# A change to a kernel

A Trainium2 kernel in raw Bass. Each change is traced through the code before it is run; then its result is given, and at the end why.

## The inputs

The reference program's inputs, by name, type and shape:

~~~text
r_dense_features: float32 [2048, 128]
ids: int32 [2048, 26]
tbl_0: float32 [12500, 128]
tbl_1: float32 [1000, 128]
tbl_2: float32 [12500, 128]
tbl_3: float32 [1000, 128]
tbl_4: float32 [125000, 128]
tbl_5: float32 [1000, 128]
tbl_6: float32 [1000, 128]
tbl_7: float32 [1000, 128]
tbl_8: float32 [1000, 128]
tbl_9: float32 [1000, 128]
tbl_10: float32 [12500, 128]
tbl_11: float32 [1000, 128]
tbl_12: float32 [12500, 128]
tbl_13: float32 [1000, 128]
tbl_14: float32 [12500, 128]
tbl_15: float32 [1250, 128]
tbl_16: float32 [1250, 128]
tbl_17: float32 [12500, 128]
tbl_18: float32 [1250, 128]
tbl_19: float32 [1000, 128]
tbl_20: float32 [12500, 128]
tbl_21: float32 [1000, 128]
tbl_22: float32 [12500, 128]
tbl_23: float32 [1250, 128]
tbl_24: float32 [12500, 128]
tbl_25: float32 [1000, 128]
W_top1: float32 [607, 512]
b_top1: float32 [512]
W_top2: float32 [512, 256]
b_top2: float32 [256]
W_top3: float32 [256, 1]
~~~

## The kernel

This version passes the check below.

~~~python
from contextlib import ExitStack
import concourse.bass as bass
from concourse import mybir
F32 = mybir.dt.float32
F32R = mybir.dt.float32r
I32 = mybir.dt.int32
ALU = mybir.AluOpType
ACT = mybir.ActivationFunctionType
P = 128
QUAD = 32
PER = P // QUAD
TILES = 2
BANK = 512
NUM_TABLES = 26
SELECTED = [3, 5, 7, 9, 11, 13, 6, 8]
def runs(features):
    out, i = [], 0
    while i < len(features):
        step = features[i + 1] - features[i] if i + 1 < len(features) else 1
        n = 1
        while i + n < len(features) and features[i + n] - features[i + n - 1] == step:
            n += 1
        out.append((i, features[i], step, n))
        i += n
    return out
def dlrm_kernel(nc: bass.Bass, dense, ids, selected_ids, tables, W1, b1, W2, b2, W3, out):
    B, D = dense.shape
    NT = len(tables)
    F = NT + 1
    H1, H2 = W1.shape[1], W2.shape[1]
    PAIRS = F * (F - 1) // 2
    MACRO = TILES * P
    NM = B // MACRO
    KC = next(k for k in range(1, 9) if PAIRS % k == 0 and PAIRS // k <= P)
    KP = PAIRS // KC
    N1, N2 = H1 // P, H2 // P
    GROUPS = MACRO // PER
    first_pair = [f * F - f * (f + 1) // 2 for f in range(F)]
    assert D == P and F <= QUAD and MACRO <= BANK and (N1, N2) == (4, 2)
    NS = len(SELECTED)
    SROWS = tables[SELECTED[0]].shape[0]
    VC = 8
    VK = SROWS // VC
    assert all(tables[f].shape[0] == SROWS for f in SELECTED) and VK * VC == SROWS and VK <= P
    HALF = VC // 2
    ID_PARTS = [range(0, (NS + 1) // 2), range((NS + 1) // 2, NS)]
    HOTS = 2
    RAWS = P * QUAD // (VC * D)
    PARTS = ("hi", "lo")
    selected_features = [f + 1 for f in SELECTED]
    gathered_features = [f for f in range(F) if f not in selected_features]
    assert gathered_features[0] == 0
    quads = [gathered_features[i:i + 4] for i in range(0, len(gathered_features), 4)]
    if NS % 2:
        feature_groups = [quads, quads[:-1] + [quads[-1][:2], quads[-1][2:]]]
    else:
        feature_groups = [quads, quads]
    UNIT_BANKS = 2
    PER_BANK = 4
    UNIT = UNIT_BANKS * PER_BANK
    UNITS = P // PER // UNIT
    SW = PER * F
    def x_order(ahead):
        def group(t, g0, g1=None):
            return [("rows", t, g) for g in range(len(feature_groups[t]))[g0:g1]]
        def table(*js):
            return [("table", j) for j in js if j < NS and ahead]
        return (group(0, 0, 2) + table(0) + group(0, 2, 4) + table(1) + group(0, 4) + table(2)
                + group(1, 0, 4) + table(3) + group(1, 4) + table(4, 5, 6, 7))
    X_USES = len(x_order(True))
    assert X_USES % 2 == 0
    def x_base(m):
        return m * X_USES + NS
    def x_use(m, *step):
        if isinstance(m, int) and m < 0:
            return X_USES - NS + step[1]
        return x_order(not isinstance(m, int) or m < NM - 1).index(step)
    def x_last(m, t):
        return x_use(m, "rows", t, len(feature_groups[t]) - 1)
    assert F % 2 == 1 and 2 * GROUPS == P
    pair_banks = [list(range(f, min(f + 8, F - 1), 2)) for f in range(0, F - 1, 8)]
    Q_CHUNK = len(pair_banks)
    Q_H1 = Q_CHUNK + KC
    Q_H2 = Q_H1 + N1
    Q_Y = Q_H2 + N2
    T_USES = Q_Y + 1
    assert T_USES % 2 == 0
    with ExitStack() as ctx:
        def sb(name, shape, dt=F32):
            return ctx.enter_context(nc.sbuf_tensor(name, shape, dt))
        def ps(name, shape):
            return ctx.enter_context(nc.psum_tensor(name, shape, F32))
        def sem(name):
            return ctx.enter_context(nc.semaphore(name))
        ident = sb("ident", [P, P])
        ids_sb = sb("ids_sb", [P, B // P, NT], I32)
        idx = [sb(f"idx{t}", [P, NT], I32) for t in range(TILES)]
        rows = [sb(f"rows{t}", [P, len(gathered_features), D]) for t in range(TILES)]
        x = [sb(f"x{t}", [D, P, QUAD]) for t in range(TILES)]
        dense_new = sb("dense_new", [D, PER, GROUPS])
        dense_t = [sb(f"dense_t_{part}", [D, PER, GROUPS], F32R) for part in PARTS]
        gram = sb("gram", [P, F, GROUPS])
        pairs = sb("pairs", [GROUPS, PER, PAIRS])
        pairs_t = sb("pairs_t", [KP, 2, KC, MACRO], F32R)
        w1d = [sb(f"w1d_{part}", [P, H1], F32R) for part in PARTS]
        w1p = [sb(f"w1p_{part}", [KP, KC, H1], F32R) for part in PARTS]
        w2 = [sb(f"w2_{part}", [P, N1, H2], F32R) for part in PARTS]
        w3 = sb("w3", [P, N2])
        bias1 = sb("bias1", [P, N1])
        bias2 = sb("bias2", [P, N2])
        h1_new = sb("h1_new", [P, 2, MACRO])
        h1 = sb("h1", [P, 2, N1, MACRO], F32R)
        h2 = sb("h2", [P, N2, MACRO])
        y = sb("y", [GROUPS, NM, PER])
        table_hi = [sb(f"table_hi{j}", [VK, VC, D], F32R) for j in range(NS)]
        table_lo = [sb(f"table_lo{j}", [VK, VC, D], F32R) for j in range(NS)]
        x_flat = x[1][:].rearrange("d b f -> d (b f)")
        RAW = VC * D
        table_raw = [x_flat[0:VK, i * RAW:(i + 1) * RAW].rearrange("k (c d) -> k c d", c=VC) for i in range(RAWS)]
        w2_raw = x_flat[:, 0:N1 * H2].rearrange("p (c n) -> p c n", c=N1)
        w1p_raw = x_flat[0:KP, RAW:RAW + KC * H1].rearrange("k (c n) -> k c n", c=KC)
        w1a_raw = h1_new[:].rearrange("p a b -> p (a b)")
        w1b_raw = h2[:].rearrange("p c b -> p (c b)")
        assert NS >= RAWS >= 3 and N1 * H2 <= RAW and KC * H1 <= 2 * RAW and 2 * MACRO == H1 == N2 * MACRO
        row_i = sb("row_i", [P, VC], I32)
        row_f = sb("row_f", [P, VC])
        ids_all = sb("ids_all", [P, NS, MACRO], I32)
        hot = [sb(f"hot{i}", [VK, VC, MACRO], F32R) for i in range(HOTS)]
        picked = sb("picked", [D, NS, MACRO])
        x_ps = [ps(f"x_ps{i}", [P, 4, P]) for i in range(2)]
        gram_ps = [ps(f"gram_ps{i}", [P, UNIT_BANKS, BANK]) for i in range(2)]
        tail_ps = [ps(f"tail_ps{i}", [P, BANK]) for i in range(2)]
        ids_loaded = sem("ids_loaded")
        dense_loaded = [sem(f"dense_loaded{t}") for t in range(TILES)]
        weights_loaded = sem("weights_loaded")
        raw_loaded = [sem(f"raw_loaded{i}") for i in range(RAWS)]
        hi_ready = sem("hi_ready")
        lo_ready = sem("lo_ready")
        ids_all_loaded = [sem(f"ids_all_loaded{h}") for h in range(2)]
        iota_ready = sem("iota_ready")
        rows_ready = sem("rows_ready")
        ident_ready = sem("ident_ready")
        pads_ready = sem("pads_ready")
        w_summed = sem("w_summed")
        w_hi_ready = [sem("w_hi_ready_act"), sem("w_hi_ready_dve")]
        w_lo_ready = sem("w_lo_ready")
        idx_ready = sem("idx_ready")
        gathers_begun = sem("gathers_begun")
        gathered = [[sem(f"gathered{t}_{g}") for g in range(len(feature_groups[t]))] for t in range(TILES)]
        hot_ready = sem("hot_ready")
        x_filled = sem("x_filled")
        x_moved = [sem(f"x_moved{i}") for i in range(2)]
        joined = [sem(f"joined{t}") for t in range(TILES)]
        dense_hi_kept = sem("dense_hi_kept")
        dense_kept = sem("dense_kept")
        pairs_hi_moved = sem("pairs_hi_moved")
        h1_moved = sem("h1_moved")
        h1_split = sem("h1_split")
        gram_filled = sem("gram_filled")
        gram_moved = [sem("gram_moved_act"), sem("gram_moved_dve")]
        tail_begun = sem("tail_begun")
        tail_filled = sem("tail_filled")
        tail_moved = [sem(f"tail_moved{i}") for i in range(2)]
        stored = sem("stored")
        def wait(eng, s, value):
            if not isinstance(value, int) or value > 0:
                eng.wait_ge(s, value)
        block = ctx.enter_context(nc.Block())
        @block.sync
        def _(sp):
            def load_dense(m, t):
                sp.dma_start(rows[t][:, 0, :], dense[bass.ds((m * TILES + t) * P, P), :]).then_inc(dense_loaded[t], 16)
            def load_ids_all(m, h):
                js = slice(ID_PARTS[h][0], ID_PARTS[h][-1] + 1)
                src = selected_ids[js, bass.ds(m * MACRO, MACRO)]
                sp.dma_start(ids_all[:, js, :], src.partition_broadcast(P)).then_inc(ids_all_loaded[h], 16)
            sp.dma_start(ids_sb[:], ids.rearrange("(t p) f -> p t f", p=P)).then_inc(ids_loaded, 16)
            load_ids_all(0, 0)
            for j in range(NS):
                if j >= RAWS:
                    sp.wait_ge(hi_ready, j - RAWS + 1)
                    sp.wait_ge(lo_ready, j - RAWS + 1)
                src = tables[SELECTED[j]].rearrange("(k c) d -> k c d", c=VC)
                sp.dma_start(table_raw[j % RAWS], src).then_inc(raw_loaded[j % RAWS], 16)
                if j == 0:
                    load_ids_all(0, 1)
                elif j <= TILES:
                    load_dense(0, j - 1)
            sp.dma_start(w1a_raw, W1[0:D, :]).then_inc(weights_loaded, 16)
            sp.dma_start(w1b_raw, W1[D + PAIRS:, :]).then_inc(weights_loaded, 16)
            sp.dma_start(w3[:], W3.rearrange("(c p) o -> p (c o)", p=P),
                         allow_slow_non_contiguous=True).then_inc(weights_loaded, 16)
            sp.dma_start(bias1[:], b1.rearrange("(c p) -> p c", p=P),
                         allow_slow_non_contiguous=True).then_inc(weights_loaded, 16)
            sp.dma_start(bias2[:], b2.rearrange("(c p) -> p c", p=P),
                         allow_slow_non_contiguous=True).then_inc(weights_loaded, 16)
            for n, (raw, src) in enumerate(((w2_raw, W2.rearrange("(c p) n -> p c n", p=P)),
                                            (w1p_raw, W1[D:D + PAIRS, :].rearrange("(c k) n -> k c n", k=KP)))):
                taken = max(j for j in range(NS) if j % RAWS in ((0,), (1, 2))[n]) + 1
                sp.wait_ge(hi_ready, taken)
                sp.wait_ge(lo_ready, taken)
                sp.dma_start(raw, src).then_inc(weights_loaded, 16)
            with sp.Fori(1, NM) as m:
                for h in range(2):
                    sp.wait_ge(hot_ready, (m - 1) * (2 * NS) + 2 * (ID_PARTS[h][-1] + 1))
                    load_ids_all(m, h)
                for t in range(TILES):
                    sp.wait_ge(x_filled, x_base(m - 1) + x_last(m - 1, t) + 1)
                    load_dense(m, t)
            sp.wait_ge(tail_moved[Q_Y % 2], 1 + T_USES // 2 * NM)
            sp.dma_start(out.rearrange("(m g s) o -> g m (s o)", m=NM, s=PER), y[:]).then_inc(stored, 16)
            sp.wait_ge(stored, 16)
        @block.gpsimd
        def _(pool):
            def gather(m, t):
                tile = m * TILES + t
                pool.tensor_copy(idx[t][:], ids_sb[:, tile, :]).then_inc(idx_ready, 1)
                pool.wait_ge(idx_ready, tile + 1)
                pool.sem_inc(gathers_begun, 1)
                i = 0
                for g, features in enumerate(feature_groups[t]):
                    for f in features:
                        if f > 0:
                            pool.indirect_dma_start(
                                out=rows[t][:, i, :], out_offset=None, in_=tables[f - 1],
                                in_offset=bass.IndirectOffsetOnAxis(ap=idx[t][:, f - 1:f], axis=0),
                            ).then_inc(gathered[t][g], 16)
                        i += 1
            pool.iota(row_i[:], pattern=[[1, VC]], base=0, channel_multiplier=VC).then_inc(iota_ready, 1)
            pool.memset(ident[:], 0.0).then_inc(ident_ready, 1)
            pool.wait_ge(ident_ready, 1)
            pool.affine_select(out=ident[:], in_=ident[:], compare_op=ALU.not_equal, fill=1.0, base=0,
                               pattern=[[-1, P]], channel_multiplier=1).then_inc(ident_ready, 1)
            pool.wait_ge(ids_loaded, 16)
            for t in range(TILES):
                gather(0, t)
            with pool.Fori(1, NM) as m:
                for t in range(TILES):
                    pool.wait_ge(x_filled, x_base(m - 1) + x_last(m - 1, t) + 1)
                    gather(m, t)
        @block.tensor
        def _(pe):
            def x_bank(m, k):
                n = x_base(m) // 2 + k // 2
                wait(pe, x_moved[k % 2], n)
                return x_ps[k % 2]
            def transposes(m, t, g0, g1):
                for g in range(g0, g1):
                    features = feature_groups[t][g]
                    pe.wait_ge(gathered[t][g], (m + 1) * 16 * sum(f > 0 for f in features))
                    if features[0] == 0:
                        pe.wait_ge(dense_loaded[t], (m + 1) * 16)
                    bank = x_bank(m, x_use(m, "rows", t, g))
                    for j, f in enumerate(features):
                        last = pe.transpose(bank[:, j, :], rows[t][:, gathered_features.index(f), :], ident[:])
                    last.then_inc(x_filled, 1)
            def select(m, j):
                if j >= NS:
                    return
                if isinstance(m, int) and m < 0:
                    pe.wait_ge(hi_ready, j + 1)
                    pe.wait_ge(lo_ready, j + 1)
                bank = x_bank(m, x_use(m, "table", j))[:].rearrange("p a b -> p (a b)")[:, 0:MACRO]
                for c in range(VC):
                    if c % HALF == 0:
                        pe.wait_ge(hot_ready, (m + 1) * (2 * NS) + (2 * j + c // HALF + 1))
                    for part in (table_hi, table_lo):
                        last = pe.matmul(bank, part[j][:, c, :], hot[j % HOTS][:, c, :],
                                         start=(c == 0 and part is table_hi),
                                         stop=(c == VC - 1 and part is table_lo))
                last.then_inc(x_filled, 1)
            def gram_products(m, t, u):
                if u == 0:
                    if isinstance(m, int) and m == 0:
                        pe.wait_ge(pads_ready, t + 1)
                    for i in range(2):
                        pe.wait_ge(x_moved[i], x_base(m) // 2 + (x_last(m, t) + 2 - i) // 2)
                    pe.wait_ge(joined[t], m + 1)
                k = t * UNITS + u
                for e in range(2):
                    wait(pe, gram_moved[e], m * (TILES * UNITS) + (k - 1))
                for i in range(UNIT):
                    a = PER * (u * UNIT + i)
                    last = pe.matmul(
                        gram_ps[k % 2][:, i // PER_BANK, (i % PER_BANK) * SW:(i % PER_BANK + 1) * SW],
                        x[t][:, a:a + PER, :], x[t][:, a:a + PER, 0:F], start=True, stop=True)
                last.then_inc(gram_filled, 1)
            def tail_bank(m, q):
                pe.wait_ge(tail_moved[q % 2], m * (T_USES // 2) + (q // 2 + 1))
                return tail_ps[q % 2]
            def tail_ready(m, q):
                pe.wait_ge(tail_moved[0], m * (T_USES // 2) + ((q + 1) // 2 + 1))
                pe.wait_ge(tail_moved[1], m * (T_USES // 2) + (q // 2 + 1))
            def pair_transposes(m, q0, q1):
                if q0 == 0:
                    for e in range(2):
                        pe.wait_ge(gram_moved[e], (m + 1) * (TILES * UNITS))
                for q in range(q0, q1):
                    bank = tail_bank(m, q)
                    for j, f in enumerate(pair_banks[q]):
                        last = pe.transpose(bank[:, j * P:(j + 1) * P],
                                            gram[:, f:f + 2, :].rearrange("p f g -> p (f g)"), ident[:])
                    last.then_inc(tail_filled, 1)
            def chunk_transposes(m, c0, c1):
                if c0 == 0:
                    tail_ready(m, Q_CHUNK)
                for c in range(c0, c1):
                    bank = tail_bank(m, Q_CHUNK + c)
                    pe.sem_inc(tail_begun, 1)
                    for s in range(PER):
                        last = pe.transpose(bank[0:KP, s * GROUPS:(s + 1) * GROUPS],
                                            pairs[:, s, c * KP:(c + 1) * KP], ident[0:GROUPS, 0:GROUPS])
                    last.then_inc(tail_filled, 1)
            def product(bank, operands):
                steps = [(w[a], v[b]) for w, v in operands for a, b in ((0, 0), (0, 1), (1, 0))]
                for i, (w, v) in enumerate(steps):
                    last = pe.matmul(bank, w, v, start=(i == 0), stop=(i == len(steps) - 1))
                last.then_inc(tail_filled, 1)
            def layer1(m, n):
                if n == 0:
                    tail_ready(m, Q_H1)
                    pe.wait_ge(dense_kept, m + 1)
                bank = tail_bank(m, Q_H1 + n)[:, 0:MACRO]
                cols = slice(n * P, (n + 1) * P)
                operands = [([w[:, cols] for w in w1d], [v[:].rearrange("p s g -> p (s g)") for v in dense_t])]
                operands += [([w[:, c, cols] for w in w1p], [pairs_t[:, i, c, :] for i in range(2)])
                             for c in range(KC)]
                product(bank, operands)
            def layer2(m, n):
                if n == 0:
                    pe.wait_ge(h1_split, 1 + (m + 1) * N1)
                bank = tail_bank(m, Q_H2 + n)[:, 0:MACRO]
                cols = slice(n * P, (n + 1) * P)
                product(bank, [([w[:, c, cols] for w in w2], [h1[:, i, c, :] for i in range(2)])
                               for c in range(N1)])
            def layer3(m):
                tail_ready(m, Q_Y)
                bank = tail_bank(m, Q_Y)
                for s in range(PER):
                    for c in range(N2):
                        last = pe.matmul(bank[0:GROUPS, s:s + 1], h2[:, c, s * GROUPS:(s + 1) * GROUPS],
                                         w3[:, c:c + 1], start=(c == 0), stop=(c == N2 - 1))
                last.then_inc(tail_filled, 1)
            def macro_tile(m, before, ahead):
                transposes(m, 0, 0, 2)
                if before:
                    pair_transposes(m - 1, 0, 2)
                if ahead:
                    select(m, 0)
                transposes(m, 0, 2, 4)
                if before:
                    pair_transposes(m - 1, 2, Q_CHUNK)
                if ahead:
                    select(m, 1)
                transposes(m, 0, 4, len(feature_groups[0]))
                if before:
                    chunk_transposes(m - 1, 0, 2)
                if ahead:
                    select(m, 2)
                gram_products(m, 0, 0)
                if before:
                    chunk_transposes(m - 1, 2, KC)
                for u in range(1, UNITS):
                    transposes(m, 1, u - 1, u)
                    gram_products(m, 0, u)
                    if before:
                        layer1(m - 1, u - 1)
                transposes(m, 1, UNITS - 1, UNITS)
                if ahead:
                    select(m, 3)
                if before:
                    layer1(m - 1, N1 - 1)
                transposes(m, 1, UNITS, len(feature_groups[1]))
                if ahead:
                    select(m, 4)
                if before:
                    layer2(m - 1, 0)
                gram_products(m, 1, 0)
                if before:
                    layer2(m - 1, 1)
                gram_products(m, 1, 1)
                if ahead:
                    select(m, 5)
                if before:
                    layer3(m - 1)
                gram_products(m, 1, 2)
                if ahead:
                    select(m, 6)
                gram_products(m, 1, 3)
                if ahead:
                    select(m, 7)
            for j in range(NS):
                select(-1, j)
            pe.wait_ge(ident_ready, 2)
            macro_tile(0, False, True)
            pe.wait_ge(w_lo_ready, 3)
            with pe.Fori(1, NM - 1) as m:
                macro_tile(m, True, True)
            macro_tile(NM - 1, True, False)
            pair_transposes(NM - 1, 0, Q_CHUNK)
            chunk_transposes(NM - 1, 0, KC)
            for n in range(N1):
                layer1(NM - 1, n)
            for n in range(N2):
                layer2(NM - 1, n)
            layer3(NM - 1)
        def gram_quadrants(copy, e, k):
            for s in (2 * e, 2 * e + 1):
                rows_s = slice(QUAD * s, QUAD * (s + 1))
                src = gram_ps[k % 2][rows_s, :, 0:PER_BANK * SW]
                src = src.rearrange("p b (i s f) -> p b i s f", s=PER, f=F)[:, :, :, s, :]
                dst = gram[rows_s, :, k * UNIT:(k + 1) * UNIT]
                last = copy(dst.rearrange("p f (b i) -> p b i f", b=UNIT_BANKS), src)
            return last
        def pair_columns(copy, q):
            for j, f0 in enumerate(pair_banks[q]):
                for i in range(2):
                    f = f0 + i
                    block_f = tail_ps[q % 2][i * GROUPS:(i + 1) * GROUPS, j * P:(j + 1) * P]
                    n = F - 1 - f
                    last = copy(pairs[:, :, first_pair[f]:first_pair[f] + n],
                                block_f.rearrange("p (s f) -> p s f", f=QUAD)[:, :, f + 1:F])
            return last
        @block.scalar
        def _(act):
            def copy(dst, src):
                return act.activation(dst, src, ACT.Copy)
            def transposes(m, t, g0, g1):
                for g in range(g0, g1):
                    features = feature_groups[t][g]
                    k = x_use(m, "rows", t, g)
                    act.wait_ge(x_filled, x_base(m) + (k + 1))
                    if g == 0:
                        wait(act, dense_kept, m)
                        copy(dense_new[:, :, t * QUAD:(t + 1) * QUAD],
                             x_ps[k % 2][:, 0, :].rearrange("p (g s) -> p s g", s=PER))
                    for i, f, step, n in runs(features):
                        last = copy(x[t][:, :, f:f + (n - 1) * step + 1:step],
                                    x_ps[k % 2][:, i:i + n, :].rearrange("p f b -> p b f"))
                    last.then_inc(x_moved[k % 2], 1)
            def select(m, j):
                if j >= NS:
                    return
                if not (isinstance(m, int) and m < 0):
                    act.wait_ge(joined[1], m + 1)
                k = x_use(m, "table", j)
                act.wait_ge(x_filled, x_base(m) + (k + 1))
                src = x_ps[k % 2][:].rearrange("p a b -> p (a b)")[:, 0:MACRO]
                copy(picked[:, j, :], src).then_inc(x_moved[k % 2], 1)
            def join(m, t):
                wait(act, gram_filled, (m - 1) * (TILES * UNITS) + (t + 1) * UNITS)
                for i in range(2):
                    act.wait_ge(x_moved[i], x_base(m) // 2)
                for i, f, step, n in runs(selected_features):
                    last = copy(x[t][:, :, f:f + (n - 1) * step + 1:step],
                                picked[:, i:i + n, t * P:(t + 1) * P].rearrange("p f b -> p b f"))
                last.then_inc(joined[t], 1)
            def keep_dense(m):
                for t in range(TILES):
                    k = x_use(m, "rows", t, 0)
                    act.wait_ge(x_moved[k % 2], x_base(m) // 2 + (k // 2 + 1))
                copy(dense_t[0][:], dense_new[:]).then_inc(dense_hi_kept, 1)
            def gram_products(m, t, u):
                k = t * UNITS + u
                act.wait_ge(gram_filled, m * (TILES * UNITS) + (k + 1))
                gram_quadrants(copy, 0, k).then_inc(gram_moved[0], 1)
            def pair_transposes(m, q):
                act.wait_ge(tail_filled, m * T_USES + (q + 1))
                pair_columns(copy, q).then_inc(tail_moved[0], 1)
            def chunk_transposes(m, c0, c1):
                for c in range(c0, c1):
                    q = Q_CHUNK + c
                    act.wait_ge(tail_filled, m * T_USES + (q + 1))
                    copy(pairs_t[:, 0, c, :], tail_ps[q % 2][0:KP, 0:MACRO]).then_inc(pairs_hi_moved, 1)
            def layer1(m, n):
                q = Q_H1 + n
                act.wait_ge(tail_filled, m * T_USES + (q + 1))
                act.wait_ge(h1_split, m * N1 + n)
                src = tail_ps[q % 2][:, 0:MACRO]
                act.activation(h1_new[:, n % 2, :], src, ACT.Relu, bias=bias1[:, n:n + 1]).then_inc(h1_moved, 1)
                act.activation(h1[:, 0, n, :], src, ACT.Relu, bias=bias1[:, n:n + 1]).then_inc(tail_moved[q % 2], 1)
            def layer2(m, n):
                q = Q_H2 + n
                act.wait_ge(tail_filled, m * T_USES + (q + 1))
                act.activation(h2[:, n, :], tail_ps[q % 2][:, 0:MACRO], ACT.Relu,
                               bias=bias2[:, n:n + 1]).then_inc(tail_moved[q % 2], 1)
            def layer3(m):
                act.wait_ge(tail_filled, m * T_USES + (Q_Y + 1))
                copy(y[:, m, :], tail_ps[Q_Y % 2][0:GROUPS, 0:PER]).then_inc(tail_moved[Q_Y % 2], 1)
            def macro_tile(m, before, ahead):
                transposes(m, 0, 0, 2)
                if before:
                    pair_transposes(m - 1, 0)
                join(m, 0)
                if not before:
                    act.wait_ge(lo_ready, NS)
                    act.wait_ge(w_lo_ready, 3)
                join(m, 1)
                if ahead:
                    select(m, 0)
                transposes(m, 0, 2, 4)
                if before:
                    pair_transposes(m - 1, 2)
                if ahead:
                    select(m, 1)
                transposes(m, 0, 4, len(feature_groups[0]))
                if before:
                    chunk_transposes(m - 1, 0, 2)
                if ahead:
                    select(m, 2)
                gram_products(m, 0, 0)
                if before:
                    chunk_transposes(m - 1, 2, KC)
                for u in range(1, UNITS):
                    transposes(m, 1, u - 1, u)
                    gram_products(m, 0, u)
                    if before:
                        layer1(m - 1, u - 1)
                transposes(m, 1, UNITS - 1, UNITS)
                if ahead:
                    select(m, 3)
                if before:
                    layer1(m - 1, N1 - 1)
                keep_dense(m)
                transposes(m, 1, UNITS, len(feature_groups[1]))
                if ahead:
                    select(m, 4)
                if before:
                    layer2(m - 1, 0)
                gram_products(m, 1, 0)
                if before:
                    layer2(m - 1, 1)
                gram_products(m, 1, 1)
                if ahead:
                    select(m, 5)
                if before:
                    layer3(m - 1)
                gram_products(m, 1, 2)
                if ahead:
                    select(m, 6)
                gram_products(m, 1, 3)
                if ahead:
                    select(m, 7)
            act.nop().then_inc(tail_moved[0], 1)
            for j in range(NS):
                act.wait_ge(raw_loaded[j % RAWS], 16 * (j // RAWS + 1))
                copy(table_hi[j][:], table_raw[j % RAWS]).then_inc(hi_ready, 1)
                if j > 0:
                    select(-1, j - 1)
            select(-1, NS - 1)
            act.wait_ge(weights_loaded, 16 * 7)
            copy(w1p[0][:], w1p_raw)
            copy(w2[0][:], w2_raw).then_inc(w_hi_ready[0], 1)
            macro_tile(0, False, True)
            with act.Fori(1, NM - 1) as m:
                macro_tile(m, True, True)
            macro_tile(NM - 1, True, False)
            for q in range(0, Q_CHUNK, 2):
                pair_transposes(NM - 1, q)
            chunk_transposes(NM - 1, 0, KC)
            for n in range(N1):
                layer1(NM - 1, n)
            for n in range(N2):
                layer2(NM - 1, n)
            layer3(NM - 1)
        @block.vector
        def _(dve):
            def copy(dst, src):
                return dve.tensor_copy(dst, src)
            def low_part(lo, whole, hi):
                return dve.tensor_tensor(lo, whole, hi.bitcast(F32), ALU.subtract)
            def selected(m, j):
                if isinstance(m, int) and m == 0:
                    return j + 1
                return x_base(m - 1) + (x_use(m - 1, "table", j) + 1)
            def build_hot(m, j, c0=0, c1=VC):
                if j >= NS:
                    return
                if c0 == 0:
                    dve.wait_ge(ids_all_loaded[0 if j in ID_PARTS[0] else 1], (m + 1) * 16)
                    if j >= HOTS:
                        dve.wait_ge(x_filled, selected(m, j - HOTS))
                    elif not (isinstance(m, int) and m == 0):
                        dve.wait_ge(x_filled, selected(m - 1, NS - HOTS + j))
                for c in range(c0, c1):
                    last = dve.tensor_scalar(hot[j % HOTS][:, c, :], ids_all[0:VK, j, :],
                                             row_f[0:VK, c:c + 1], None, ALU.is_equal)
                    if c % HALF == HALF - 1:
                        last.then_inc(hot_ready, 1)
            def keep_dense(m):
                dve.wait_ge(dense_hi_kept, m + 1)
                low_part(dense_t[1][:], dense_new[:], dense_t[0][:]).then_inc(dense_kept, 1)
            def gram_products(m, k):
                dve.wait_ge(gram_filled, m * (TILES * UNITS) + (k + 1))
                gram_quadrants(copy, 1, k).then_inc(gram_moved[1], 1)
            def pair_transposes(m, q):
                dve.wait_ge(tail_filled, m * T_USES + (q + 1))
                pair_columns(copy, q).then_inc(tail_moved[1], 1)
            def chunk_transposes(m, c0, c1):
                for c in range(c0, c1):
                    q = Q_CHUNK + c
                    dve.wait_ge(pairs_hi_moved, m * KC + (c + 1))
                    low_part(pairs_t[:, 1, c, :], tail_ps[q % 2][0:KP, 0:MACRO],
                             pairs_t[:, 0, c, :]).then_inc(tail_moved[q % 2], 1)
            def layer1(m, n):
                dve.wait_ge(h1_moved, m * N1 + (n + 1))
                dve.wait_ge(tail_moved[(Q_H1 + n) % 2], m * (T_USES // 2) + ((Q_H1 + n) // 2 + 2))
                low_part(h1[:, 1, n, :], h1_new[:, n % 2, :], h1[:, 0, n, :]).then_inc(h1_split, 1)
            def macro_tile(m, before, ahead):
                hots = build_hot if ahead else lambda *a: None
                if not before:
                    split_weights()
                hots(m + 1, 0)
                if before:
                    pair_transposes(m - 1, 1)
                hots(m + 1, 1)
                if before:
                    pair_transposes(m - 1, 3)
                hots(m + 1, 2, 0, HALF)
                if before:
                    chunk_transposes(m - 1, 0, 2)
                hots(m + 1, 2, HALF, VC)
                gram_products(m, 0)
                if before:
                    chunk_transposes(m - 1, 2, KC)
                gram_products(m, 1)
                if before:
                    layer1(m - 1, 0)
                hots(m + 1, 3, 0, HALF)
                gram_products(m, 2)
                if before:
                    layer1(m - 1, 1)
                hots(m + 1, 3, HALF, VC)
                gram_products(m, 3)
                if before:
                    layer1(m - 1, 2)
                hots(m + 1, 4)
                if before:
                    layer1(m - 1, 3)
                keep_dense(m)
                hots(m + 1, 5, 0, HALF)
                gram_products(m, UNITS)
                hots(m + 1, 5, HALF, VC)
                hots(m + 1, 6, 0, HALF)
                gram_products(m, UNITS + 1)
                hots(m + 1, 6, HALF, VC)
                gram_products(m, UNITS + 2)
                hots(m + 1, 7)
                gram_products(m, UNITS + 3)
            def split_weights():
                dve.wait_ge(weights_loaded, 16 * 7)
                dve.tensor_tensor(w1a_raw, w1a_raw, w1b_raw, ALU.add).then_inc(w_summed, 1)
                dve.wait_ge(w_summed, 1)
                copy(w1d[0][:], w1a_raw).then_inc(w_hi_ready[1], 1)
                dve.wait_ge(w_hi_ready[0], 1)
                low_part(w1p[1][:], w1p_raw, w1p[0][:]).then_inc(w_lo_ready, 1)
                low_part(w2[1][:], w2_raw, w2[0][:]).then_inc(w_lo_ready, 1)
                dve.wait_ge(w_hi_ready[1], 1)
                low_part(w1d[1][:], w1a_raw, w1d[0][:]).then_inc(w_lo_ready, 1)
                dve.wait_ge(lo_ready, NS)
                dve.wait_ge(w_lo_ready, 3)
                dve.memset(x[1][:, :, F:QUAD], 0.0).then_inc(pads_ready, 1)
            dve.nop().then_inc(tail_moved[1], 1)
            dve.nop().then_inc(h1_split, 1)
            dve.memset(x[0][:, :, F:QUAD], 0.0).then_inc(pads_ready, 1)
            dve.wait_ge(iota_ready, 1)
            copy(row_f[:], row_i[:]).then_inc(rows_ready, 1)
            dve.wait_ge(rows_ready, 1)
            for j in range(NS):
                build_hot(0, j)
                dve.wait_ge(hi_ready, j + 1)
                low_part(table_lo[j][:], table_raw[j % RAWS], table_hi[j][:]).then_inc(lo_ready, 1)
            macro_tile(0, False, True)
            with dve.Fori(1, NM - 1) as m:
                macro_tile(m, True, True)
            macro_tile(NM - 1, True, False)
            for q in range(1, Q_CHUNK, 2):
                pair_transposes(NM - 1, q)
            chunk_transposes(NM - 1, 0, KC)
            for n in range(N1):
                layer1(NM - 1, n)
_INS = (["r_dense_features", "ids"] + [f"tbl_{f}" for f in range(NUM_TABLES)]
        + ["W_top1", "b_top1", "W_top2", "b_top2", "W_top3"])
def kernel(**inputs):
    import numpy as _np
    import concourse.bacc as _bacc
    from concourse import mybir as _mybir
    from concourse.bass_utils import run_bass_kernel_spmd as _run
    nc = _bacc.Bacc("TRN2", target_bir_lowering=False, num_devices=1)
    given = {name: _np.ascontiguousarray(inputs[name]) for name in _INS}
    given["selected_ids"] = _np.ascontiguousarray(given["ids"].T[SELECTED])
    arrays, aps = {}, {}
    for name, a in given.items():
        arrays[f"in_{name}_dram"] = a
        aps[name] = nc.dram_tensor(f"in_{name}_dram", a.shape, _mybir.dt.from_np(a.dtype), kind="ExternalInput").ap()
    batch = inputs["r_dense_features"].shape[0]
    out = nc.dram_tensor("out_0_dram", (batch, 1), _mybir.dt.float32, kind="ExternalOutput").ap()
    dlrm_kernel(nc, aps["r_dense_features"], aps["ids"], aps["selected_ids"],
                [aps[f"tbl_{f}"] for f in range(NUM_TABLES)],
                aps["W_top1"], aps["b_top1"], aps["W_top2"], aps["b_top2"], aps["W_top3"], out)
    r = _run(nc, [arrays], core_ids=[0])
    return r.results[0]["out_0_dram"]
~~~

## The check

Each version is built for the chip and then run in the instruction-level simulator with its race detector on. The run must end, and the outputs must be finite and agree with the reference within bounds. A version can fail by a data race, a semaphore race, a deadlock, NaN or inf, wrong values, a read of memory that it has not written, or a refusal by the build. The simulator fills memory that was never written with NaN and refuses most reads of bytes that still belong to an earlier tile.

## Change 1, to the kernel above

~~~diff
--- before.py
+++ after.py
@@ -12,7 +12,7 @@
 TILES = 2
 BANK = 512
 NUM_TABLES = 26
-SELECTED = [3, 5, 7, 9, 11, 13, 6, 8]
+SELECTED = [3, 5, 7, 9, 11, 13]
 def runs(features):
     out, i = [], 0
     while i < len(features):
~~~

### Trace

1. The diff has one hunk: `SELECTED` drops its last two entries, 6 and 8. NS goes 8→6. Affected are `gathered_features`, `feature_groups`, `rows`, `table_hi/lo`, `picked`, `ids_all`, `ID_PARTS`, the x order with `x_base`, the raw-slot reloads and the thresholds of `x_filled`, `x_moved`, `hot_ready`, `hi_ready`, `lo_ready`.

2. Groups. `selected_features` = [4,6,8,10,12,14], so 21 of 27 features are gathered. quads = [0-3], [5,7,9,11], [13,15,16,17], [18-21], [22-25], [26]. NS is even, so both tiles have 6 groups. `runs([13,15,16,17])` gives (0,13,2,2) and (2,16,1,2); `runs([26])` gives (0,26,1,1), which reads only `x_ps[k % 2][:, 0:1, :]`, the one block PE wrote. `runs(selected_features)` gives one run, slice 4:15:2, six columns from `picked[:, 0:6]`. All 27 columns of x are written.

3. Build assertions. X_USES = 6+6+6 = 18, even. RAWS = 128*32/1024 = 4, and `NS >= RAWS >= 3` holds with 6. Space per partition: `rows` grows 2 KiB over two tiles, while the tables lose 16 KiB and `picked` and `ids_all` lose 2 KiB each. Two more `gathered` semaphores make about 55 in all, against the 256 on the core, of which some are reserved. Space and counts fit.

4. Does the hard-coded order of transposes and selects still match `x_order`? Indices: t0 groups 0,1 → 0,1; table0 2; groups 2,3 → 3,4; table1 5; groups 4,5 → 6,7; table2 8; t1 groups 0-3 → 9-12; table3 13; groups 4,5 → 14,15; tables 4,5 → 16,17. PE and ACT call `transposes(m, 0, 4, len(feature_groups[0]))`, then t1 groups 0..3 through u, `select(m, 3)`, `transposes(m, 1, UNITS, len(...))`, select 4, later 5. `if j >= NS: return` removes selects 6 and 7 on both. The orders agree.

5. Bank counts. Preload: `x_use(-1, "table", j)` = 12+j and `x_base(-1)` = -12, so PE waits `x_moved` ≥ j//2. Six preloads leave 3 per parity, and `x_base(0)//2` = 3, which `join(0, t)` awaits. Macro 1 starts at 24, and 12 per parity is 3+9. `gram_products` for t=0 has x_last 7: increments (9)//2 = 4 and (8)//2 = 4, matching uses 0-7. t=1 has 15: 8 and 8. Last macro, no tables: x_last is 5 and 11, giving 3/3 and 6/6. Exact.

6. Are raw slots overwritten early? Table 4 reloads slot 0 after `hi_ready`, `lo_ready` ≥ 1, table 5 slot 1 after 2. `w2_raw` (slot 0) waits for 5, `w1p_raw` (slots 1,2) for 6, and six increments exist. The memset of x[1] and ACT's `join(0, 1)` wait `lo_ready` 6 and `w_lo_ready` 3. Readers are finished in each case.

7. One-hot buffers. `ID_PARTS` is 0-2 and 3-5. SP waits `hot_ready` ≥ 12(m-1)+6 and +12; each j gives two increments, so both halves have been consumed before reload. `build_hot(1, 0)` waits `selected(0, 4)` = 5, the preload use of slot 0; j=1 waits 6. In later macros j=0,1 await tables 4,5 of the previous round, the same slots.

8. Could the shorter order deadlock? DVE builds hot 4 after select 2, before its layer1(3); PE needs hot 4 only after its own layer1(3). DVE's hot 5 waits for select 3, which PE issued before layer1(3). Its second half follows gram k=4, and PE runs k=4 and k=5 before select 5. During preload, hot j waits for select j-2, which needs tables and hots already done and, from j=4, ACT's copy of select j-4. No cycle.

9. Gathers and dense. The group with feature 26 alone waits (m+1)*16, one gather. Pool and SP refill `rows` after `x_filled` ≥ x_base(m-1)+8 or +16, past every transpose of that tile; m-1 is at most NM-2, so the order with tables applies. Before the last macro, `keep_dense` uses k=0 and 9, on ACT's already issued moves, and waits `x_moved[1]` ≥ x_base/2+5; in the last macro it uses k=0 and 6 and waits `x_moved[0]` ≥ x_base/2+4.

10. Weighing: every count re-derives from NS consistently. The riskiest new access is the reload of slots 1,2 by `w1p_raw`, closed by `sp.wait_ge(lo_ready, taken)` with taken 6. The forecast is a pass.

Verdict before the run: it passes the check (chance of passing: 94 in 100).

### Result

The version passed the check.

## Why change 1 passed

A near version failed with a data race:

~~~text
PsumBankConflict: PSUM bank conflict (core 0): Activation READ(x_ps1) and the earlier PE WRITE(x_ps1) both use PSUM bank 1, partitions 0-31, and nothing orders them: the earlier instruction is PE instruction #120 and engine Activation is only synchronized with PE instructions through #112.
Prior Instruction I-580 :  PE Matmult out=[dt.float32@x_ps1_set+384:[[512, 128], [1, 128]]] in=[dt.float32@ident_set:[[128, 128], [1, 128]], dt.float32@rows0_set+896:[[2560, 128], [1, 128]]] start_tensor_calc=True stop_tensor_calc=True is_transpose=True tile_size=(128, 128) tile_position=(0, 0)  update:S[x_filled]++1
[cut]
~~~

From that version to this one:

~~~diff
--- before.py
+++ after.py
@@ -13,5 +13,5 @@
 BANK = 512
 NUM_TABLES = 26
-SELECTED = [3, 5, 7, 9, 11, 13, 6]
+SELECTED = [3, 5, 7, 9, 11, 13]
 def runs(features):
     out, i = [], 0
~~~

The place that could most easily break is the count in `n = x_base(m) // 2 + k // 2`, which assumes each bank of `x_ps` has had `x_base(m) // 2` uses before macro-tile m. That holds only when `x_base(m)`, `m * X_USES + NS`, is even.

The builder asserts `X_USES % 2 == 0`, but no line asserts it for NS. With six tables `x_base(0)` is 6, each bank gets three preload uses, and every wait is exact.

The near version has seven tables, and its groups (5 and 6, plus 7 tables) still give `X_USES` 18, so the assertion passes. `x_base(0)` is 7. Preload j sits in bank (11+j) % 2, so bank 1 gets four uses and bank 0 three.

For k=1 of macro-tile 0, PE waits `x_moved[1]` ≥ 3 where 4 is needed. The copy of `select(-1, 6)` out of `x_ps1` is then not ordered before the next transposes into that bank.

The message fits: seven selects of 16 matmuls make #112, the point to which Activation is synchronized. Two groups of four transposes end at #120, which reads `rows0_set+896`, index 7. The Activation instruction is cut from the message, but the code fixes it: `select(-1, 6)` on ACT waits for `x_filled` ≥ 7, which is #112, and ACT's next read of `x_ps1` waits for 9, which is #120, so that read is the select copy.

The rule that two engines must be ordered on a bank comes from the message and from the Trainium skill's page on PSUM.

The trace in hindsight. The forecast was right. Step 5 decided it: it ran the preload and macro-tile counts by bank and found three preload uses per parity, equal to `x_base(0)//2`. That is the equality which fails in the near version, where bank 1 has four uses against a wait of three. Step 3 checked that `X_USES` is 18; step 5 supplied the evenness of NS, which no assertion covers. The last step named the `w1p_raw` reload as the riskiest access; its wait of 6 recounts correctly. The pass supports the no-cycle finding of step 8 in the simulator; a run on a chip is not run.

To carry over. When a change alters how many preload uses come before an alternating two-bank sequence, count the uses of each bank separately. A halved total such as `x_base(m) // 2` is exact for both banks only when the number of earlier uses is even.
